# A change to a kernel

A Trainium2 kernel in raw Bass for eight cores. Each change is traced through the code before it is run; then its result is given, and at the end why.

## The inputs

From the reference program:

~~~python
kernel_name = 'mk_sandwich_d1_jaxref_1024_9bad88'
def setup_inputs(seed: int = 0):
    np.random.seed(seed)
    _w = jnp.asarray
    def _L0_attn_setup():
        import jax, jax.numpy as jnp
        import numpy as np
        B, S, D = (4, 2048, 1024)
        DK, DV = (1024, 1024)
        key = jax.random.key(seed)
        ks = jax.random.split(key, 5)
        x = jax.random.normal(ks[0], (B, S, D), dtype=jnp.float32)
        scale = 1.0 / np.sqrt(D)
        Wq = jax.random.normal(ks[1], (D, DK), dtype=jnp.float32) * scale
        Wk = jax.random.normal(ks[2], (D, DK), dtype=jnp.float32) * scale
        Wv = jax.random.normal(ks[3], (D, DV), dtype=jnp.float32) * scale
        Wo = jax.random.normal(ks[4], (DV, DV), dtype=jnp.float32) * (1.0 / np.sqrt(DV))
        return {'x': x, 'Wq': Wq, 'Wk': Wk, 'Wv': Wv, 'Wo': Wo}
    _L0_attn_in = _L0_attn_setup()
    def _L0_ffn_setup():
        import jax, jax.numpy as jnp
        import numpy as np
        GROUP = 16
        EPS = 1e-05
        def _dequant(q, scale):
            w = q.astype(jnp.float32) / 7.5 - 1.0
            return w * jnp.repeat(scale, GROUP, axis=1)
        def _qlora_linear(x, q, scale, bias, la, lb):
            w = _dequant(q, scale)
            base = jnp.einsum('btd,od->bto', x, w) + bias
            lora = jnp.einsum('btr,or->bto', jnp.einsum('btd,rd->btr', x, la), lb)
            return base + lora
        def _layernorm(x, g, b):
            mu = jnp.mean(x, axis=-1, keepdims=True)
            var = jnp.mean(jnp.square(x - mu), axis=-1, keepdims=True)
            return (x - mu) * jax.lax.rsqrt(var + EPS) * g + b
        key = jax.random.key(seed)
        ks = jax.random.split(key, 6)
        D, R, B, T = (1024, 32, 8, 4096)
        x = jax.random.normal(ks[0], (B, T, D), dtype=jnp.float32)
        qweights = jax.random.randint(ks[1], (6, D, D), 0, 16, dtype=jnp.int32)
        scales = jax.random.uniform(ks[2], (6, D, D // GROUP), dtype=jnp.float32)
        biases = jax.random.normal(ks[3], (6, D), dtype=jnp.float32) * 0.02
        lora_a = jax.random.normal(ks[4], (6, R, D), dtype=jnp.float32) * 0.02
        lora_b = jax.random.normal(ks[5], (6, D, R), dtype=jnp.float32) * 0.02
        ln_gamma = jnp.ones((3, D), dtype=jnp.float32)
        ln_beta = jnp.zeros((3, D), dtype=jnp.float32)
        return {'x': x, 'qweights': qweights, 'scales': scales, 'biases': biases, 'lora_a': lora_a, 'lora_b': lora_b, 'ln_gamma': ln_gamma, 'ln_beta': ln_beta}
    _L0_ffn_in = _L0_ffn_setup()
    _d = {
        "L0_attn_x": _L0_attn_in["x"],
        "L0_attn_Wq": _L0_attn_in["Wq"],
        "L0_attn_Wk": _L0_attn_in["Wk"],
        "L0_attn_Wv": _L0_attn_in["Wv"],
        "L0_attn_Wo": _L0_attn_in["Wo"],
        "L0_ffn_qweights": _L0_ffn_in["qweights"],
        "L0_ffn_scales": _L0_ffn_in["scales"],
        "L0_ffn_biases": _L0_ffn_in["biases"],
        "L0_ffn_lora_a": _L0_ffn_in["lora_a"],
        "L0_ffn_lora_b": _L0_ffn_in["lora_b"],
        "L0_ffn_ln_gamma": _L0_ffn_in["ln_gamma"],
        "L0_ffn_ln_beta": _L0_ffn_in["ln_beta"],
    }
    _x0 = _d["L0_attn_x"]
    _d["L0_attn_x"] = jax.random.normal(jax.random.fold_in(jax.random.key(seed), 1), (8, 4096, 1024), dtype=_x0.dtype)
    del _x0
    return _d
~~~

## The kernel

This version passes the check below. Parts that the changes do not touch are left out, as marked.

~~~python
import numpy as np
import ml_dtypes
import concourse.bass as bass
import concourse.mybir as mybir
from concourse.bass_utils import run_bass_kernel_spmd
from contextlib import ExitStack
F32 = mybir.dt.float32
BF16 = mybir.dt.bfloat16
I32 = mybir.dt.int32
AF = mybir.ActivationFunctionType
ALU = mybir.AluOpType
AX = mybir.AxisListType
D = 1024
NJ = 8
R = 32
NL = 6
EPS = 1e-5
NEG = -1.0e30
LNEXP = "natural_log_exp_and_others"
GELU = "gelu_and_others"
LE = 8
LT = 9
LV = 10
LA = 8
def build(S):
    NT = S // 128
    NG = S // 512
    NP = NG // 2
    nc = bass.Bass("TRN2", target_bir_lowering=False)
    x_h = nc.dram_tensor("x", [S, D], F32, kind="ExternalInput").ap()
    wqT_h = nc.dram_tensor("wqT", [D, D], F32, kind="ExternalInput").ap()
    wkT_h = nc.dram_tensor("wkT", [D, D], F32, kind="ExternalInput").ap()
    wvT_h = nc.dram_tensor("wvT", [D, D], F32, kind="ExternalInput").ap()
    wo_h = nc.dram_tensor("wo", [D, D], F32, kind="ExternalInput").ap()
    qwT_h = nc.dram_tensor("qwT", [NL, D, D], I32, kind="ExternalInput").ap()
    scT_h = nc.dram_tensor("scT", [NL, 64, D], F32, kind="ExternalInput").ap()
    la_h = nc.dram_tensor("la", [NL, R, D], F32, kind="ExternalInput").ap()
    lbT_h = nc.dram_tensor("lbT", [NL, R, D], F32, kind="ExternalInput").ap()
    brow_h = nc.dram_tensor("brow", [NL, 1, D], F32, kind="ExternalInput").ap()
    bcol_h = nc.dram_tensor("bcol", [128, NL * NJ], F32, kind="ExternalInput").ap()
    gcol_h = nc.dram_tensor("gcol", [128, 3 * NJ], F32, kind="ExternalInput").ap()
    tcol_h = nc.dram_tensor("tcol", [128, 3 * NJ], F32, kind="ExternalInput").ap()
    idb_h = nc.dram_tensor("idb", [128, 128], BF16, kind="ExternalInput").ap()
    mk_h = nc.dram_tensor("mk", [128, 128], BF16, kind="ExternalInput").ap()
    out_h = nc.dram_tensor("out", [S, D], F32, kind="ExternalOutput").ap()
    x2s = nc.dram_tensor("x2s", [S, D], F32, kind="Internal").ap()
    h0s = nc.dram_tensor("h0s", [NT, 128, D], BF16, kind="Internal").ap()
    wfs = nc.dram_tensor("wfs", [NL * NJ, 128, D], BF16, kind="Internal").ap()
# ... lines 49 to 57 left out
    NK = len(tile_of)
    NSTEP = NK + LV + 5
    ends_at = {final[n] + LV: n for n in range(NT)}
    def grp(n):
        return (NT - 1 - n) // 4
    def new_group(s):
        return s < NK and chunk_of[s] == 0 and (NT - 1 - tile_of[s]) % 4 == 3
    PS0 = final[3] + LV + 4
    prep_at = {PS0 + 2 * q: q for q in range(NL * NJ)}
    pq_wvo, pq_m, pq_qp, pq_qk, pq_lw = {}, {}, {}, {}, {}
    pt_xa, pt_p, pt_x2 = {}, {}, {}
    u = 0
    for m in range(3, NJ):
        for h in range(2):
# ... lines 72 to 75 left out
            pq_m[m, h] = u
            u += 1
    y = 0
    for tt in range(NT):
        pt_xa[tt] = y
        y += 1
    for s in range(NSTEP):
        if new_group(s):
            for m in range(NJ):
# ... lines 85 to 93 left out
            for h in range(2):
                pq_lw[prep_at[s], h] = u
                u += 1
        if s - 4 in ends_at:
            pt_x2[ends_at[s - 4]] = y
            y += 1
    NPQ, NPT = u, y
    def c1(g, b, e):
        return 8 * ((g * 3 + b) * 2 + e)
    def c2(g, b, e):
        return 8 * ((g * 2 + b) * 2 + e)
    def ring1(g, b, e, m):
        return 80 * g + 32 * b + 8 * e + m
    def ring2(g, b, e, m):
        return 80 * g + 32 * b + 16 + 8 * e + m
    def cf(g, e, t):
        return (g * 2 + e) * 4 + t
    def ln_ffn(g, b, e):
        return 3 * NT + 14 * g + 2 * b + e + 1
    def ln_before(g, b, e):
        if b == 0 and e == 0:
            return ln_ffn(g - 1, 2, 1)
        return ln_ffn(g, b, e) - 1
    OUTER = ExitStack()
    EO = OUTER.enter_context
    def sem(name):
        return EO(nc.semaphore(name))
    with OUTER:
        d_const, d_cols = sem("d_const"), sem("d_cols")
        d_x = [sem("d_x%d" % i) for i in range(4)]
        d_w = [sem("d_w%d" % i) for i in range(4)]
        d_b1 = sem("d_b1")
        d_xr = [sem("d_xr%d" % i) for i in range(3)]
        d_x2 = [sem("d_x2%d" % i) for i in range(3)]
        d_h0 = [sem("d_h0%d" % i) for i in range(2)]
        d_qw = [sem("d_qw%d" % i) for i in range(2)]
# ... lines 130 to 136 left out
        v_set, v_bn, v_sa, v_xn, v_pq, v_vp = (sem(n) for n in ("v_set", "v_bn", "v_sa", "v_xn", "v_pq", "v_vp"))
        v_b1, v_nm, v_er, v_s1, v_x2, v_s2, v_x2n = (sem(n) for n in (
            "v_b1", "v_nm", "v_er", "v_s1", "v_x2", "v_s2", "v_x2n"))
        v_wv, v_mw, v_ws = (sem(n) for n in ("v_wv", "v_mw", "v_ws"))
        v_sq, v_z, v_h, v_lo, v_mv, v_s3 = (sem(n) for n in ("v_sq", "v_z", "v_h", "v_lo", "v_mv", "v_s3"))
        a_wc, a_ln, a_rs, a_pt, a_vp, a_exp = (sem(n) for n in ("a_wc", "a_ln", "a_rs", "a_pt", "a_vp", "a_exp"))
# ... lines 143 to 145 left out
        p_pq, p_pt, p_vp, p_av = (sem(n) for n in ("p_pq", "p_pt", "p_vp", "p_av"))
        p_wv, p_l1, p_var, p_l2, p_f = (sem(n) for n in ("p_wv", "p_l1", "p_var", "p_l2", "p_f"))
        ident = EO(nc.sbuf_tensor("ident", [128, 128], BF16))
        maskn = EO(nc.sbuf_tensor("maskn", [128, 128], BF16))
        onesm = EO(nc.sbuf_tensor("onesm", [128, 128], BF16))
        bcol = EO(nc.sbuf_tensor("bcol_sb", [128, NL * NJ], F32))
        gcol = EO(nc.sbuf_tensor("gcol_sb", [128, 3 * NJ], F32))
        tcol = EO(nc.sbuf_tensor("tcol_sb", [128, 3 * NJ], F32))
        b1c = EO(nc.sbuf_tensor("b1c", [128, 3 * NJ], F32))
        bsum = EO(nc.sbuf_tensor("bsum", [128, 4], F32))
        epst = EO(nc.sbuf_tensor("epst", [128, 1], F32))
        zero = EO(nc.sbuf_tensor("zero", [128, 1], F32))
        bn = EO(nc.sbuf_tensor("bn", [128, 4 * 12], F32))
        mva = EO(nc.sbuf_tensor("mva", [128, 4 * 2], F32))
        mv1 = EO(nc.sbuf_tensor("mv1", [128, 4 * 2], F32))
        mv2 = EO(nc.sbuf_tensor("mv2", [128, 4 * 2], F32))
        lnc = EO(nc.sbuf_tensor("lnc", [128, 4], F32))
        rsa = EO(nc.sbuf_tensor("rsa", [128, 4], F32))
        rs1 = EO(nc.sbuf_tensor("rs1", [128, 4], F32))
        mr1 = EO(nc.sbuf_tensor("mr1", [128, 4], F32))
        rs2 = EO(nc.sbuf_tensor("rs2", [128, 4], F32))
        rt = EO(nc.sbuf_tensor("rt", [128, 4], F32))
        er = EO(nc.sbuf_tensor("er", [128, 4], F32))
        vv = EO(nc.sbuf_tensor("vv", [128, 4], F32))
        wsum = EO(nc.sbuf_tensor("wsum", [128, 4], F32))
        nmw = EO(nc.sbuf_tensor("nmw", [128, 2], F32))
        nmf = EO(nc.sbuf_tensor("nmf", [128, 4], F32))
        mx = EO(nc.sbuf_tensor("mx", [128, NT * NJ], F32))
        nmx = EO(nc.sbuf_tensor("nmx", [128, NT], F32))
        rsum = EO(nc.sbuf_tensor("rsum", [128, NT * NJ], F32))
        def views(*specs):
            made = []
            for group in specs[:-1]:
                with ExitStack() as tmp:
                    made += [tmp.enter_context(nc.sbuf_tensor(nm, [128, ne], ty)) for nm, ne, ty in group]
            return made + [EO(nc.sbuf_tensor(nm, [128, ne], ty)) for nm, ne, ty in specs[-1]]
        hTfA, RK0 = views([("hTfA", 4096, F32)], [("RK0", 8192, BF16)])
        RK = [RK0] + [EO(nc.sbuf_tensor("RK%d" % c, [128, 8192], BF16)) for c in range(1, NG - 1)]
# ... lines 184 to 194 left out
        wst, gTA, gTB, qT, pr, ptr, x2n = views(
            [("wst", 4096, F32)], [("gTA", 4096, BF16), ("gTB", 4096, BF16)],
            [("qT", 4096, BF16), ("pr", 2048, BF16), ("ptr", 1024, BF16), ("x2n", 1024, BF16)])
        loB, xtB, xr = views([("loB", 4096, BF16), ("xtB", 2048, F32)], [("xr", 4096, F32)])
        yB = xr
        xn, rsB, lnv, x2nT = views([("xn", 2048, BF16)], [("rsB", 512, F32), ("lnv", 512, F32)],
                                   [("x2nT", 2048, BF16)])
        b1row, lab = views([("b1row", 1024, F32)], [("lab", 2048, BF16)])
        qwt, wbf = (qwt0, qwt1), (wst0, wst1)
        W = [RK[NG - 2 - l] for l in range(NL)]
        WVT, WOB, WQT, WKT = RK[4], RK[5], RK[6], RK[7]
# ... lines 206 to 209 left out
        PQf = EO(nc.psum_tensor("PQf", [128, 1024], F32))
        AV0 = EO(nc.psum_tensor("AV0", [128, 1024], F32))
        AV1 = EO(nc.psum_tensor("AV1", [128, 1024], F32))
        with ExitStack() as tmp:
            PTf = tmp.enter_context(nc.psum_tensor("PTf", [128, 1024], F32))
        PT0 = EO(nc.psum_tensor("PT0", [128, 1024], BF16))
        PT1 = EO(nc.psum_tensor("PT1", [128, 1024], BF16))
        PT, AV, FP = (PT0, PT1), (AV0, AV1), (AV1, PTf, PQf)
        PQ = (PQf[:, 0:512], PQf[:, 512:1024])
        LIN = (PQ[0], PQ[1], AV0[:, 0:512])
        SIX = (PQ[0], PQ[1], AV0[:, 0:512], AV0[:, 512:1024], AV1[:, 0:512], AV1[:, 512:1024])
        VAR = AV0[:, 512:1024]
        def sl(t, i, n):
            return t[:, i * n:(i + 1) * n]
        def col(t, n):
            return t[:, n % 4:n % 4 + 1]
        def xnT(c, j):
            return RK[c][:, j * 512:(j + 1) * 512]
        def val(c, b, h):
            return RK[c][:, 4096 + b * 1024 + h * 512:4096 + b * 1024 + (h + 1) * 512]
        def wt(t, j, m):
            return t[:, j * 1024 + m * 128:j * 1024 + (m + 1) * 128]
        def hb(e, j):
            return hTb[e][:].rearrange("p (s j t) -> p j s t", s=4, j=NJ)[:, j]
        def t4(ap):
            return ap.rearrange("p (s t) -> p s t", s=4)
        with nc.Block() as block:
            @block.sync
            def _(q):
                q.dma_start(out=ident[:], in_=idb_h).then_inc(d_const, 16)
                q.dma_start(out=maskn[:], in_=mk_h).then_inc(d_const, 16)
                for k in range(32):
                    half, j = divmod(k // 2, NJ)
                    if k >= 4:
                        q.wait_ge(a_wc, k - 3)
                    q.dma_start(out=sl(wst, k % 4, 1024),
                                in_=wsrc[2 * half + k % 2][j * 128:(j + 1) * 128, :]).then_inc(d_w[k % 4], 16)
                    if k == 20:
                        q.dma_start(out=bcol[:], in_=bcol_h).then_inc(d_cols, 16)
                        q.dma_start(out=gcol[:], in_=gcol_h).then_inc(d_cols, 16)
                        q.dma_start(out=tcol[:], in_=tcol_h).then_inc(d_cols, 16)
                for b in range(3):
                    if b:
                        q.wait_ge(v_b1, b)
                    q.dma_start(out=b1row[:], in_=brow_h[2 * b].broadcast_to([128, 1024])).then_inc(d_b1, 16)
                def load_x(n):
                    i = NT - 1 - n
                    q.dma_start(out=sl(xr, n % 3, 1024),
                                in_=x_h[i * 128:(i + 1) * 128, :]).then_inc(d_xr[n % 3], 16)
                def store_h0(n):
                    q.wait_ge(a_pt, pt_x2[n] + 1)
                    q.dma_start(out=h0s[NT - 1 - n], in_=sl(x2nT, n % 2, 1024)).then_inc(d_h0[n % 2], 16)
                q.wait_ge(v_xn, NT)
                for n in range(3):
                    load_x(n)
                for n in range(NT):
                    i = NT - 1 - n
                    q.wait_ge(v_x2, n + 1)
                    q.dma_start(out=x2s[i * 128:(i + 1) * 128, :],
                                in_=sl(xr, n % 3, 1024)).then_inc(d_x2[n % 3], 16)
                    if n >= 1:
                        store_h0(n - 1)
                        if n + 2 < NT:
                            q.wait_ge(d_x2[(n - 1) % 3], 16 * ((n - 1) // 3 + 1))
                            q.wait_ge(v_x2n, n)
                            load_x(n + 2)
                    if n >= 8 and n % 4 == 0:
                        l = n // 4 - 2
                        q.wait_ge(p_av, final[n - 1] + 1)
                        for i2 in range(2):
                            q.wait_ge(d_ws[i2], 16 * 4 * (l + 1))
                        q.dma_start(out=W[l][:].rearrange("p (j o) -> p j o", j=NJ),
                                    in_=wfs[l * NJ:(l + 1) * NJ].rearrange("j p o -> p j o")).then_inc(d_wl[l], 16)
                store_h0(NT - 1)
                def load_h(g, e):
                    c = NG - 1 - 2 * g - e
                    if g == 0:
                        q.wait_ge(a_exp, NK)
                        q.wait_ge(p_pq, NPQ)
                    else:
                        q.wait_ge(p_f, cf(g - 1, e, 3) + 1)
                    for i2 in range(2):
                        q.wait_ge(d_h0[i2], 16 * (2 * (2 * g + e + 1)))
                    q.dma_start(out=hTb[e][:].rearrange("p (s f) -> p s f", s=4),
                                in_=h0s[4 * c:4 * c + 4].rearrange("s p f -> p s f")).then_inc(d_hb[e], 16)
                def load_x2(g, e, t):
                    row0 = (NG - 1 - 2 * g - e) * 512 + t * 128
                    if t < 2:
                        q.wait_ge(a_g, c1(g, 2, e) + 8)
                    else:
                        q.wait_ge(d_out[e][t % 2], 16 * (2 * g + 1))
                    q.dma_start(out=sl(xt[e], t % 2, 1024), in_=x2s[row0:row0 + 128, :]).then_inc(d_xt[e][t % 2], 16)
# ... lines 302 to 317 left out
            def _(g):
                def load_q(k):
                    l, j = divmod(k, NJ)
                    g.dma_start(out=qwt[k % 2][:], in_=qwT_h[l, j * 128:(j + 1) * 128, :]).then_inc(d_qw[k % 2], 16)
                def load_s(k, h):
                    l, j = divmod(k, NJ)
                    g.dma_start(out=sl(sct, h, 512), in_=scT_h[l, j * 8:(j + 1) * 8, h * 512:(h + 1) * 512]
                                .unsqueeze(1).broadcast_to([8, 16, 512])).then_inc(d_sc[h], 16)
                def store_w(k):
                    g.wait_ge(v_ws, k + 1)
                    g.dma_start(out=wfs[k], in_=wbf[k % 2][:]).then_inc(d_ws[k % 2], 16)
                def load_lab(l):
                    g.dma_start(out=lab[0:R, 0:1024], in_=la_h[l]).then_inc(d_lab, 16)
                    g.dma_start(out=lab[0:R, 1024:2048], in_=lbT_h[l]).then_inc(d_lab, 16)
                g.wait_ge(p_av, final[3] + 1)
                load_q(0)
                load_s(0, 0)
                load_s(0, 1)
                load_q(1)
                load_lab(0)
                for k in range(NL * NJ):
                    tw = qwt[k % 2][:].bitcast(F32)
                    g.wait_ge(d_qw[k % 2], 16 * (k // 2 + 1))
                    g.tensor_scalar(out=tw, in0=qwt[k % 2][:], scalar1=1.0 / 7.5, scalar2=-1.0, op0=ALU.mult,
                                    op1=ALU.add).then_inc(g_tw, 1)
                    g.wait_ge(g_tw, 3 * k + 1)
                    for h in range(2):
                        g.wait_ge(d_sc[h], 16 * (k + 1))
                        th = sl(tw, h, 512)
                        g.tensor_tensor(out=th, in0=th, in1=sl(sct, h, 512), op=ALU.mult).then_inc(g_tw, 1)
                        if k + 1 < NL * NJ:
                            g.wait_ge(g_tw, 3 * k + 2 + h)
                            load_s(k + 1, h)
                    if k:
                        store_w(k - 1)
                        if k + 1 < NL * NJ:
                            load_q(k + 1)
                    if k % NJ == NJ - 1 and k + 1 < NL * NJ:
                        g.wait_ge(p_pq, pq_lw[k, 1] + 1)
                        load_lab(k // NJ + 1)
                store_w(NL * NJ - 1)
                for gg in range(NP):
                    for e in range(2):
                        for t in range(4):
                            row0 = (NG - 1 - 2 * gg - e) * 512 + t * 128
                            f = cf(gg, e, t)
                            dst = sl(xt[e], t % 2, 1024)
                            g.wait_ge(a_fo, f + 1)
                            g.wait_ge(d_xt[e][t % 2], 16 * (2 * gg + t // 2 + 1))
                            g.tensor_tensor(out=dst, in0=sl(hTf[e], t, 1024), in1=dst, op=ALU.add).then_inc(g_o, 1)
                            g.wait_ge(g_o, f + 1)
                            g.dma_start(out=out_h[row0:row0 + 128, :], in_=dst).then_inc(d_out[e][t % 2], 16)
                for e in range(2):
                    for i in range(2):
                        g.wait_ge(d_out[e][i], 16 * 2 * NP)
            @block.tensor
            def _(t):
                def pq(u):
                    if u >= 2:
                        t.wait_ge(v_pq, u - 1)
                    return PQ[u % 2]
                def pt(y):
                    if y >= 2:
                        t.wait_ge(a_pt, y - 1)
                    return PT[y % 2]
                def product(a, b, places):
                    t.wait_ge(v_wv, 2)
                    for m in range(NJ):
                        for h in range(2):
                            if (m, h) not in places:
                                continue
                            bank = pq(places[m, h])
                            for j in range(NJ):
                                mm = t.matmul(bank, lhsT=wt(a, j, m),
                                              rhs=b[:, j * 1024 + h * 512:j * 1024 + (h + 1) * 512],
                                              start=(j == 0), stop=(j == NJ - 1))
                            mm.then_inc(p_pq, 1)
                t.wait_ge(d_const, 32)
                for j in range(NJ):
                    t.wait_ge(a_wc, 2 * j + 2)
                    for o in range(6):
# ... lines 399 to 401 left out
                        if j == NJ - 1:
                            mm.then_inc(p_wv, 1)
                for tt in range(NT + LA):
                    if tt == LA:
# ... lines 406 to 408 left out
                        product(WQT, WKT, pq_m)
                    if tt >= LA:
                        k = tt - LA
                        t.wait_ge(a_pt, pt_xa[k] + 1)
                        t.wait_ge(v_pq, pq_wvo[NJ - 1, 1] + 1)
                        for h in range(2):
                            if k >= 2:
# ... lines 416 to 418 left out
                            for j in range(NJ):
                                mm = t.matmul(AV[k % 2][:, h * 512:(h + 1) * 512],
                                              lhsT=RK[k // 4][:, j * 512 + (k % 4) * 128:j * 512 + (k % 4 + 1) * 128],
                                              rhs=wvo[:, j * 1024 + h * 512:j * 1024 + (h + 1) * 512],
                                              start=(j == 0), stop=(j == NJ - 1))
                            mm.then_inc(p_vp, 1)
                    if 1 <= tt <= NT:
                        k = tt - 1
                        bank = pt(pt_xa[k])
                        t.wait_ge(v_xn, k + 1)
                        for j in range(NJ):
                            mm = t.transpose(sl(bank, j, 128), xn[:, (k % 2) * 1024 + j * 128:(k % 2) * 1024 + (j + 1) * 128],
                                             ident[:])
                        mm.then_inc(p_pt, 1)
                t.wait_ge(v_vp, NT)
                t.wait_ge(a_vp, NT)
                for s in range(NSTEP):
                    if new_group(s):
                        c = grp(tile_of[s])
                        t.wait_ge(v_pq, pq_m[NJ - 1, 1] + 1)
                        for m in range(NJ):
                            bank = pq(pq_qp[c, m])
                            for j in range(NJ):
                                mm = t.matmul(bank, lhsT=wt(MM, j, m), rhs=xnT(c, j),
                                              start=(j == 0), stop=(j == NJ - 1))
                            mm.then_inc(p_pq, 1)
                    if s < NK:
                        n, c, w = tile_of[s], chunk_of[s], width[s]
# ... lines 447 to 449 left out
                        for m in range(NJ):
# ... lines 451 to 454 left out
                            if m == 0 and c == i // 4:
                                t.matmul(bank[:, (w - 1) * 128:w * 128], lhsT=ident[:], rhs=maskn[:],
                                         start=False, stop=False)
                        mm.then_inc(p_pq, 1)
                    if 0 <= s - LT < NK:
                        k = s - LT
                        bank = pt(pt_p[k])
                        t.wait_ge(a_exp, k + 1)
                        for b in range(width[k]):
                            mm = t.transpose(sl(bank, b, 128), pr[:, (k % 4) * 512 + b * 128:(k % 4) * 512 + (b + 1) * 128],
                                             ident[:])
                        mm.then_inc(p_pt, 1)
                    if 0 <= s - LV < NK:
                        k = s - LV
                        n, c, w = tile_of[k], chunk_of[k], width[k]
                        t.wait_ge(a_pt, pt_p[k] + 1)
                        if c == 0 and n >= 2:
                            t.wait_ge(a_lnb, n - 1)
                        for b in range(w):
                            for h in range(2):
                                mm = t.matmul(AV[n % 2][:, h * 512:(h + 1) * 512],
                                              lhsT=ptr[:, (k % 2) * 512 + b * 128:(k % 2) * 512 + (b + 1) * 128],
                                              rhs=val(c, b, h), start=(c == 0 and b == 0),
                                              stop=(k == final[n] and b == w - 1))
                        mm.then_inc(p_av, 1)
                    if s in prep_at:
                        k = prep_at[s]
# ... lines 482 to 484 left out
                            t.matmul(bank, lhsT=lab[0:R, (k % NJ) * 128:(k % NJ + 1) * 128],
                                     rhs=lab[0:R, 1024 + h * 512:1024 + (h + 1) * 512],
                                     start=True, stop=True).then_inc(p_pq, 1)
                    if s - 4 in ends_at:
                        n = ends_at[s - 4]
                        bank = pt(pt_x2[n])
                        t.wait_ge(v_x2n, n + 1)
                        for j in range(NJ):
                            mm = t.transpose(sl(bank, j, 128), sl(x2n, j, 128), ident[:])
                        mm.then_inc(p_pt, 1)
                def free1(u):
                    if u < 3:
                        t.wait_ge(v_pq, NPQ)
                        t.wait_ge(a_lnb, NT)
                        return
                    gg, r0 = divmod(u - 3, 80)
                    b, r0 = divmod(r0, 32)
                    second, r0 = divmod(r0, 16)
                    e, m = divmod(r0, 8)
                    if second:
                        t.wait_ge(v_h, c2(gg, b, e) + m + 1)
                    else:
                        t.wait_ge(a_y, c1(gg, b, e) + m + 1)
                def variance(g, b, e, m):
                    k = c1(g, b, e)
                    t.wait_ge(v_sq, k + m + 1)
                    if m == 0 and k:
                        t.wait_ge(a_ln, ln_before(g, b, e))
                    mm = t.matmul(VAR, lhsT=onesm[:], rhs=sl(gT[e], m, 512), start=(m == 0), stop=(m == NJ - 1))
                    if m == NJ - 1:
                        mm.then_inc(p_var, 1)
                def lin1(g, b, e, before):
                    wl = W[2 * b]
# ... lines 518 to 522 left out
                    for m in range(NJ):
                        u = ring1(g, b, e, m)
                        free1(u)
                        for j in range(NJ):
                            if b and m == 0:
                                t.wait_ge(a_hb, c2(g, b - 1, e) + j + 1)
                            mm = t.matmul(LIN[u % 3], lhsT=wt(wl, j, m), rhs=hb(e, j),
                                          start=(j == 0), stop=(j == NJ - 1))
                        mm.then_inc(p_l1, 1)
                        if m < 2 and before is not None:
                            variance(*before, 6 + m)
# ... lines 534 to 549 left out
                def last(g, e, before):
                    t.wait_ge(d_wl[5], 16)
                    for ss in range(4):
# ... lines 553 to 560 left out
                        for h in range(2):
# ... lines 562 to 570 left out
                            for o in range(4 * h, 4 * h + 4):
# ... lines 572 to 576 left out
                                mm = t.matmul(dst, lhsT=loS[e][:, o * 512 + ss * 128:o * 512 + (ss + 1) * 128],
                                              rhs=ident[:], start=False, stop=(o == 4 * h + 3))
                        mm.then_inc(p_f, 1)
                for g in range(NP):
                    for b in range(3):
# ... lines 582 to 590 left out
            def _(v):
                n_bn = 0
                def stats(k, src0, src1, mv):
                    nonlocal n_bn
                    b0 = (k % 4) * 12
                    v.bn_stats(out=bn[:, b0:b0 + 6], in_=src0).then_inc(v_bn, 1)
                    v.bn_stats(out=bn[:, b0 + 6:b0 + 12], in_=src1).then_inc(v_bn, 1)
                    n_bn += 2
                    v.wait_ge(v_bn, n_bn)
                    return v.bn_aggr(out=mv[:, (k % 4) * 2:(k % 4) * 2 + 2], in_=bn[:, b0:b0 + 12])
# ... lines 601 to 603 left out
                def xnorm(tt):
                    v.wait_ge(a_rs, tt + 1)
                    if tt >= 2:
                        v.wait_ge(p_pt, pt_xa[tt - 2] + 1)
                    k = tt % 4
                    v.tensor_scalar(out=sl(xn, tt % 2, 1024), in0=sl(xr, k, 1024), scalar1=mva[:, 2 * k:2 * k + 1],
                                    scalar2=col(rsa, tt), op0=ALU.subtract, op1=ALU.mult).then_inc(v_xn, 1)
                for o in range(6):
                    v.wait_ge(p_wv, o + 1)
                    v.tensor_copy(out=wvo[:, o * 512:(o + 1) * 512], in_=SIX[o]).then_inc(v_wv, 1)
                for tt in range(NT + LA):
# ... lines 615 to 640 left out
                    if tt >= NT and tt - NT < 3:
                        b = tt - NT
                        v.wait_ge(d_b1, 16 * (b + 1))
                        v.tensor_reduce(out=bsum[:, b:b + 1], in_=b1row[:], axis=AX.X, op=ALU.add,
                                        negate=True).then_inc(v_b1, 1)
                v.wait_ge(d_cols, 48)
                v.wait_ge(v_b1, 3)
                for b in range(3):
                    v.scalar_tensor_tensor(out=sl(b1c, b, NJ), in0=bsum[:, b:b + 1].broadcast_to([128, NJ]),
                                           scalar=1.0 / 1024.0, in1=sl(bcol, 2 * b, NJ), op0=ALU.mult,
                                           op1=ALU.add).then_inc(v_b1, 1)
                for s in range(NSTEP):
                    if new_group(s):
# ... lines 654 to 697 left out
                    if s - 3 in ends_at:
                        n = ends_at[s - 3]
                        k = n % 4
                        v.wait_ge(a_rs2, n + 1)
                        if n >= 1:
                            v.wait_ge(p_pt, pt_x2[n - 1] + 1)
                        v.tensor_scalar(out=x2n[:], in0=sl(xr, n % 3, 1024), scalar1=mv2[:, 2 * k:2 * k + 1],
                                        scalar2=col(rs2, n), op0=ALU.subtract, op1=ALU.mult).then_inc(v_x2n, 1)
                    if s in prep_at:
                        k = prep_at[s]
# ... lines 708 to 712 left out
                        for h in range(2):
# ... lines 714 to 721 left out
                            else:
                                mm = v.scalar_tensor_tensor(out=wbf[k % 2][:, h * 512:(h + 1) * 512], in0=th,
                                                            scalar=1.0, in1=PQ[u % 2],
                                                            op0=ALU.mult, op1=ALU.add)
                                mm.then_inc(v_pq, 1)
                        if l % 2 == 0:
                            kc = 8 * (l // 2) + k % NJ
# ... lines 729 to 738 left out
                def square(g, b, e, m):
                    v.wait_ge(a_y, c1(g, b, e) + m + 1)
                    if m == 0:
# ... lines 742 to 745 left out
                        else:
                            v.wait_ge(a_pt, NPT)
                            v.wait_ge(p_av, NK)
                            v.wait_ge(p_pt, NPT)
                    ya = sl(yS[e], m, 512)
                    v.tensor_tensor(out=sl(gT[e], m, 512), in0=ya, in1=ya, op=ALU.mult).then_inc(v_sq, 1)
                def scaled(g, b, e, j):
                    ya = sl(yS[e], j, 512)
                    v.wait_ge(a_rstd, c1(g, b, e) // 8 + 1)
                    v.tensor_tensor(out=ya, in0=ya, in1=rstd[e][:], op=ALU.mult).then_inc(v_z, 1)
                def update(g, b, e, m):
                    u = ring2(g, b, e, m)
                    v.wait_ge(p_l2, c2(g, b, e) + m + 1)
                    dst = t4(sl(hTf[e], m, 512))
                    if b == 0 and m == 0 and g:
                        v.wait_ge(g_o, cf(g - 1, e, 3) + 1)
                    v.scalar_tensor_tensor(out=dst, in0=t4(LIN[u % 3]), scalar=bcol[:, (2 * b + 1) * NJ + m:(2 * b + 1) * NJ + m + 1],
                                           in1=(hb(e, m) if b == 0 else dst), op0=ALU.add, op1=ALU.add).then_inc(v_h, 1)
                def rest(g, e, j):
                    v.wait_ge(a_g, c1(g, 2, e) + j // 2 + 1)
                    v.wait_ge(a_hb, c2(g, 1, e) + j + 1)
                    v.scalar_tensor_tensor(out=t4(sl(loS[e], j, 512)), in0=t4(sl(hTf[e], j, 512)),
                                           scalar=bcol[:, 5 * NJ + j:5 * NJ + j + 1], in1=hb(e, j),
                                           op0=ALU.add, op1=ALU.subtract).then_inc(v_lo, 1)
                def row_stats(g, e, ss):
                    f = cf(g, e, ss)
                    k = f % 4
                    bank = FP[f % 3]
                    v.wait_ge(p_f, f + 1)
                    if f >= 4:
                        v.wait_ge(a_fo, f - 3)
                    stats(f, bank[:, 0:512], bank[:, 512:1024], mv2).then_inc(v_mv, 1)
                    v.wait_ge(v_mv, f + 1)
                    v.tensor_scalar(out=col(nmf, f), in0=mv2[:, 2 * k:2 * k + 1], scalar1=-1.0, scalar2=None,
                                    op0=ALU.mult).then_inc(v_s3, 1)
                share = (0, 0, 1, 2, 1, 2, 1, 1)
                def scale_some(g, b, e, m):
                    j0 = sum(share[:m])
                    for j in range(j0, j0 + share[m]):
                        scaled(g, b, e, j)
# ... lines 786 to 810 left out
            def _(a):
                n_ln = 0
                def rstd_of(var, bias, dst):
                    nonlocal n_ln
                    lc = lnc[:, n_ln % 2:n_ln % 2 + 1]
                    n_ln += 1
                    a.activation(out=lc, in_=var, func=AF.Ln, bias=bias, scale=1.0).then_inc(a_ln, 1)
                    a.wait_ge(a_ln, n_ln)
                    return a.activation(out=dst, in_=lc, func=AF.Exp, bias=zero[:], scale=-0.5)
                def load_x(tt):
                    k = tt % 4
                    a.dma_start(out=sl(xr, k, 1024), in_=x_h[tt * 128:(tt + 1) * 128, :]).then_inc(d_x[k], 16)
                def cast(k):
                    half, j = divmod(k // 2, NJ)
                    a.wait_ge(d_w[k % 4], 16 * (k // 4 + 1))
                    a.copy(out=sl(wdst[2 * half + k % 2], j, 1024), in_=sl(wst, k % 4, 1024)).then_inc(a_wc, 1)
                a.preload_act_table_set(LNEXP)
                for k in range(12):
# ... lines 829 to 834 left out
                for tt in range(NT + LA):
# ... lines 836 to 842 left out
                    if tt >= LA:
                        k = tt - LA
                        a.wait_ge(p_vp, 2 * k + 1)
                        a.copy(out=val(k // 4, k % 4, 0), in_=AV[k % 2][:, 0:512]).then_inc(a_vp, 1)
                    if 1 <= tt <= NT:
                        k = tt - 1
                        y = pt_xa[k]
                        a.wait_ge(p_pt, y + 1)
                        a.copy(out=RK[k // 4][:, 0:4096].rearrange("p (j t) -> p j t", j=NJ)[:, :, (k % 4) * 128:(k % 4 + 1) * 128],
                               in_=PT[y % 2][:].rearrange("p (j t) -> p j t", j=NJ)).then_inc(a_pt, 1)
                        if k + 4 < NT:
                            a.wait_ge(v_xn, k + 1)
                            load_x(k + 4)
                for s in range(NSTEP):
                    if 0 <= s - LE < NK:
                        k = s - LE
                        n, c, w = tile_of[k], chunk_of[k], width[k]
                        a.wait_ge(v_nm, n + 1)
                        if k >= 4:
                            a.wait_ge(p_pt, pt_p[k - 4] + 1)
                        a.activation(out=pr[:, (k % 4) * 512:(k % 4) * 512 + w * 128],
                                     in_=SR[:, (k % 9) * 512:(k % 9) * 512 + w * 128], func=AF.Exp,
                                     bias=nmx[:, n:n + 1], scale=1.0,
                                     accum_out=rsum[:, n * NJ + c:n * NJ + c + 1]).then_inc(a_exp, 1)
                    if 0 <= s - LT < NK:
                        k = s - LT
                        y = pt_p[k]
                        w = width[k]
                        a.wait_ge(p_pt, y + 1)
                        if k >= 2:
                            a.wait_ge(p_av, k - 1)
                        a.copy(out=ptr[:, (k % 2) * 512:(k % 2) * 512 + w * 128],
                               in_=PT[y % 2][:, 0:w * 128]).then_inc(a_pt, 1)
                    if s - 1 in ends_at:
                        n = ends_at[s - 1]
# ... lines 878 to 888 left out
                        k = n % 4
                        a.wait_ge(v_s2, n + 1)
                        rstd_of(mv2[:, 2 * k + 1:2 * k + 2], epst[:], col(rs2, n)).then_inc(a_rs2, 1)
                    if s - 4 in ends_at:
                        n = ends_at[s - 4]
                        y = pt_x2[n]
                        a.wait_ge(p_pt, y + 1)
                        if n >= 2:
                            a.wait_ge(d_h0[n % 2], 16 * (n // 2))
                        a.copy(out=sl(x2nT, n % 2, 1024), in_=PT[y % 2][:]).then_inc(a_pt, 1)
                def take(g, b, e, m):
                    u = ring1(g, b, e, m)
                    a.wait_ge(p_l1, c1(g, b, e) + m + 1)
                    if b == 0 and m == 0:
                        if g:
                            a.wait_ge(p_f, cf(g - 1, e, 3) + 1)
                            for i in range(2):
                                a.wait_ge(d_out[e][i], 16 * 2 * g)
                        elif e == 0:
                            a.wait_ge(v_b1, 6)
                            a.wait_ge(p_pq, NPQ)
                        else:
                            a.wait_ge(v_x2n, NT)
                            for i in range(3):
                                a.wait_ge(d_x2[i], 16 * ((NT - 1 - i) // 3 + 1))
                    a.activation(out=sl(yS[e], m, 512), in_=LIN[u % 3], func=AF.Identity,
                                 bias=b1c[:, b * NJ + m:b * NJ + m + 1], scale=1.0).then_inc(a_y, 1)
                def deviation(g, b, e):
                    nonlocal n_ln
                    k = c1(g, b, e) // 8
                    if k == 0:
                        for i in range(2):
                            a.wait_ge(d_h0[i], 16 * (NT // 2))
                    a.preload_act_table_set(LNEXP)
                    a.wait_ge(p_var, k + 1)
# ... lines 924 to 928 left out
                def gelu(g, b, e, j):
                    a.wait_ge(v_z, c1(g, b, e) + j + 1)
                    a.activation(out=sl(gT[e], j, 512), in_=sl(yS[e], j, 512), func=AF.Gelu,
                                 scale=gcol[:, b * NJ + j:b * NJ + j + 1],
                                 bias=tcol[:, b * NJ + j:b * NJ + j + 1]).then_inc(a_g, 1)
                def round_h(g, b, e, m):
                    a.wait_ge(v_h, c2(g, b, e) + m + 1)
                    a.copy(out=hb(e, m), in_=t4(sl(hTf[e], m, 512))).then_inc(a_hb, 1)
                def row_out(g, e, ss):
                    f = cf(g, e, ss)
                    k = f % 4
                    a.wait_ge(v_s3, f + 1)
                    rstd_of(mv2[:, 2 * k + 1:2 * k + 2], epst[:], col(rs1, f)).then_inc(a_rs1, 1)
                    a.wait_ge(a_rs1, NT + 2 * f + 1)
                    a.activation(out=col(mr1, f), in_=col(nmf, f), func=AF.Copy, scale=col(rs1, f)).then_inc(a_rs1, 1)
                    a.wait_ge(a_rs1, NT + 2 * f + 2)
                    a.wait_ge(v_lo, 8 * (2 * g + e) + 8)
                    a.activation(out=sl(hTf[e], ss, 1024), in_=FP[f % 3][:], func=AF.Identity,
                                 scale=col(rs1, f), bias=col(mr1, f)).then_inc(a_fo, 1)
                share = (0, 0, 1, 2, 1, 2, 1, 1)
                def gelu_some(g, b, e, m):
                    j0 = sum(share[:m])
                    for j in range(j0, j0 + share[m]):
                        gelu(g, b, e, j)
# ... lines 953 to 978 left out
def _cols(v):
    k = v.shape[0]
    return np.ascontiguousarray(v.reshape(k, 8, 128).transpose(2, 0, 1).reshape(128, k * 8), np.float32)
# ... lines 982 to 1009 left out
~~~

## The check

Each version is built for the chip and then run in the instruction-level simulator with its race detector on. The run must end, and the outputs must be finite and agree with the reference within bounds. A version can fail by a data race, a semaphore race, a deadlock, NaN or inf, wrong values, a read of memory that it has not written, or a refusal by the build. The simulator fills memory that was never written with NaN and refuses most reads of bytes that still belong to an earlier tile.

## Change 1, to the kernel above

~~~diff
--- before.py
+++ after.py
@@ -65,7 +65,7 @@
     PS0 = final[3] + LV + 4
     prep_at = {PS0 + 2 * q: q for q in range(NL * NJ)}
     pq_wvo, pq_m, pq_qp, pq_qk, pq_lw = {}, {}, {}, {}, {}
-    pt_xa, pt_p, pt_x2 = {}, {}, {}
+    pt_p = {}
     u = 0
     for m in range(3, NJ):
         for h in range(2):
@@ -76,9 +76,6 @@
             pq_m[m, h] = u
             u += 1
     y = 0
-    for tt in range(NT):
-        pt_xa[tt] = y
-        y += 1
     for s in range(NSTEP):
         if new_group(s):
             for m in range(NJ):
@@ -94,9 +91,6 @@
             for h in range(2):
                 pq_lw[prep_at[s], h] = u
                 u += 1
-        if s - 4 in ends_at:
-            pt_x2[ends_at[s - 4]] = y
-            y += 1
     NPQ, NPT = u, y
     def c1(g, b, e):
         return 8 * ((g * 3 + b) * 2 + e)
@@ -123,6 +117,8 @@
         d_x = [sem("d_x%d" % i) for i in range(4)]
         d_w = [sem("d_w%d" % i) for i in range(4)]
         d_b1 = sem("d_b1")
+        d_ta = [sem("d_ta%d" % i) for i in range(2)]
+        d_tb = [sem("d_tb%d" % i) for i in range(2)]
         d_xr = [sem("d_xr%d" % i) for i in range(3)]
         d_x2 = [sem("d_x2%d" % i) for i in range(3)]
         d_h0 = [sem("d_h0%d" % i) for i in range(2)]
@@ -238,7 +234,16 @@
             def _(q):
                 q.dma_start(out=ident[:], in_=idb_h).then_inc(d_const, 16)
                 q.dma_start(out=maskn[:], in_=mk_h).then_inc(d_const, 16)
+                def turn_x(tt):
+                    q.wait_ge(v_xn, tt + 1)
+                    if tt >= 2:
+                        q.wait_ge(d_ta[tt % 2], 16 * (tt // 2))
+                    q.dma_start_transpose(
+                        out=RK[tt // 4][:, 0:4096].rearrange("p (j t) -> p j t", j=NJ)[:, :, (tt % 4) * 128:(tt % 4 + 1) * 128],
+                        in_=sl(xn, tt % 2, 1024)).then_inc(d_ta[tt % 2], 16)
                 for k in range(32):
+                    if k >= 20 and k % 2 == 0:
+                        turn_x((k - 20) // 2)
                     half, j = divmod(k // 2, NJ)
                     if k >= 4:
                         q.wait_ge(a_wc, k - 3)
@@ -248,18 +253,26 @@
                         q.dma_start(out=bcol[:], in_=bcol_h).then_inc(d_cols, 16)
                         q.dma_start(out=gcol[:], in_=gcol_h).then_inc(d_cols, 16)
                         q.dma_start(out=tcol[:], in_=tcol_h).then_inc(d_cols, 16)
-                for b in range(3):
-                    if b:
-                        q.wait_ge(v_b1, b)
-                    q.dma_start(out=b1row[:], in_=brow_h[2 * b].broadcast_to([128, 1024])).then_inc(d_b1, 16)
                 def load_x(n):
                     i = NT - 1 - n
                     q.dma_start(out=sl(xr, n % 3, 1024),
                                 in_=x_h[i * 128:(i + 1) * 128, :]).then_inc(d_xr[n % 3], 16)
+                def turn_h(n):
+                    q.wait_ge(v_x2n, n + 1)
+                    if n >= 2:
+                        q.wait_ge(d_h0[n % 2], 16 * (n // 2))
+                    q.dma_start_transpose(out=sl(x2nT, n % 2, 1024).rearrange("p (j t) -> p j t", j=NJ),
+                                          in_=x2n[:]).then_inc(d_tb[n % 2], 16)
                 def store_h0(n):
-                    q.wait_ge(a_pt, pt_x2[n] + 1)
+                    q.wait_ge(d_tb[n % 2], 16 * (n // 2 + 1))
                     q.dma_start(out=h0s[NT - 1 - n], in_=sl(x2nT, n % 2, 1024)).then_inc(d_h0[n % 2], 16)
-                q.wait_ge(v_xn, NT)
+                for tt in range(6, NT):
+                    turn_x(tt)
+                    if tt == 28:
+                        q.dma_start(out=b1row[:], in_=brow_h[0].broadcast_to([128, 1024])).then_inc(d_b1, 16)
+                for b in range(1, 3):
+                    q.wait_ge(v_b1, b)
+                    q.dma_start(out=b1row[:], in_=brow_h[2 * b].broadcast_to([128, 1024])).then_inc(d_b1, 16)
                 for n in range(3):
                     load_x(n)
                 for n in range(NT):
@@ -268,11 +281,12 @@
                     q.dma_start(out=x2s[i * 128:(i + 1) * 128, :],
                                 in_=sl(xr, n % 3, 1024)).then_inc(d_x2[n % 3], 16)
                     if n >= 1:
-                        store_h0(n - 1)
+                        turn_h(n - 1)
                         if n + 2 < NT:
                             q.wait_ge(d_x2[(n - 1) % 3], 16 * ((n - 1) // 3 + 1))
-                            q.wait_ge(v_x2n, n)
                             load_x(n + 2)
+                    if n >= 2:
+                        store_h0(n - 2)
                     if n >= 8 and n % 4 == 0:
                         l = n // 4 - 2
                         q.wait_ge(p_av, final[n - 1] + 1)
@@ -280,6 +294,8 @@
                             q.wait_ge(d_ws[i2], 16 * 4 * (l + 1))
                         q.dma_start(out=W[l][:].rearrange("p (j o) -> p j o", j=NJ),
                                     in_=wfs[l * NJ:(l + 1) * NJ].rearrange("j p o -> p j o")).then_inc(d_wl[l], 16)
+                turn_h(NT - 1)
+                store_h0(NT - 2)
                 store_h0(NT - 1)
                 def load_h(g, e):
                     c = NG - 1 - 2 * g - e
@@ -409,7 +425,7 @@
                         product(WQT, WKT, pq_m)
                     if tt >= LA:
                         k = tt - LA
-                        t.wait_ge(a_pt, pt_xa[k] + 1)
+                        t.wait_ge(d_ta[k % 2], 16 * (k // 2 + 1))
                         t.wait_ge(v_pq, pq_wvo[NJ - 1, 1] + 1)
                         for h in range(2):
                             if k >= 2:
@@ -422,14 +438,6 @@
                                               rhs=wvo[:, j * 1024 + h * 512:j * 1024 + (h + 1) * 512],
                                               start=(j == 0), stop=(j == NJ - 1))
                             mm.then_inc(p_vp, 1)
-                    if 1 <= tt <= NT:
-                        k = tt - 1
-                        bank = pt(pt_xa[k])
-                        t.wait_ge(v_xn, k + 1)
-                        for j in range(NJ):
-                            mm = t.transpose(sl(bank, j, 128), xn[:, (k % 2) * 1024 + j * 128:(k % 2) * 1024 + (j + 1) * 128],
-                                             ident[:])
-                        mm.then_inc(p_pt, 1)
                 t.wait_ge(v_vp, NT)
                 t.wait_ge(a_vp, NT)
                 for s in range(NSTEP):
@@ -485,13 +493,6 @@
                             t.matmul(bank, lhsT=lab[0:R, (k % NJ) * 128:(k % NJ + 1) * 128],
                                      rhs=lab[0:R, 1024 + h * 512:1024 + (h + 1) * 512],
                                      start=True, stop=True).then_inc(p_pq, 1)
-                    if s - 4 in ends_at:
-                        n = ends_at[s - 4]
-                        bank = pt(pt_x2[n])
-                        t.wait_ge(v_x2n, n + 1)
-                        for j in range(NJ):
-                            mm = t.transpose(sl(bank, j, 128), sl(x2n, j, 128), ident[:])
-                        mm.then_inc(p_pt, 1)
                 def free1(u):
                     if u < 3:
                         t.wait_ge(v_pq, NPQ)
@@ -604,7 +605,7 @@
                 def xnorm(tt):
                     v.wait_ge(a_rs, tt + 1)
                     if tt >= 2:
-                        v.wait_ge(p_pt, pt_xa[tt - 2] + 1)
+                        v.wait_ge(d_ta[tt % 2], 16 * (tt // 2))
                     k = tt % 4
                     v.tensor_scalar(out=sl(xn, tt % 2, 1024), in0=sl(xr, k, 1024), scalar1=mva[:, 2 * k:2 * k + 1],
                                     scalar2=col(rsa, tt), op0=ALU.subtract, op1=ALU.mult).then_inc(v_xn, 1)
@@ -700,7 +701,7 @@
                         k = n % 4
                         v.wait_ge(a_rs2, n + 1)
                         if n >= 1:
-                            v.wait_ge(p_pt, pt_x2[n - 1] + 1)
+                            v.wait_ge(d_tb[(n - 1) % 2], 16 * ((n - 1) // 2 + 1))
                         v.tensor_scalar(out=x2n[:], in0=sl(xr, n % 3, 1024), scalar1=mv2[:, 2 * k:2 * k + 1],
                                         scalar2=col(rs2, n), op0=ALU.subtract, op1=ALU.mult).then_inc(v_x2n, 1)
                     if s in prep_at:
@@ -844,15 +845,9 @@
                         k = tt - LA
                         a.wait_ge(p_vp, 2 * k + 1)
                         a.copy(out=val(k // 4, k % 4, 0), in_=AV[k % 2][:, 0:512]).then_inc(a_vp, 1)
-                    if 1 <= tt <= NT:
-                        k = tt - 1
-                        y = pt_xa[k]
-                        a.wait_ge(p_pt, y + 1)
-                        a.copy(out=RK[k // 4][:, 0:4096].rearrange("p (j t) -> p j t", j=NJ)[:, :, (k % 4) * 128:(k % 4 + 1) * 128],
-                               in_=PT[y % 2][:].rearrange("p (j t) -> p j t", j=NJ)).then_inc(a_pt, 1)
-                        if k + 4 < NT:
-                            a.wait_ge(v_xn, k + 1)
-                            load_x(k + 4)
+                    if 1 <= tt and tt + 3 < NT:
+                        a.wait_ge(v_xn, tt)
+                        load_x(tt + 3)
                 for s in range(NSTEP):
                     if 0 <= s - LE < NK:
                         k = s - LE
@@ -889,13 +884,6 @@
                         k = n % 4
                         a.wait_ge(v_s2, n + 1)
                         rstd_of(mv2[:, 2 * k + 1:2 * k + 2], epst[:], col(rs2, n)).then_inc(a_rs2, 1)
-                    if s - 4 in ends_at:
-                        n = ends_at[s - 4]
-                        y = pt_x2[n]
-                        a.wait_ge(p_pt, y + 1)
-                        if n >= 2:
-                            a.wait_ge(d_h0[n % 2], 16 * (n // 2))
-                        a.copy(out=sl(x2nT, n % 2, 1024), in_=PT[y % 2][:]).then_inc(a_pt, 1)
                 def take(g, b, e, m):
                     u = ring1(g, b, e, m)
                     a.wait_ge(p_l1, c1(g, b, e) + m + 1)
~~~

### Trace

1. Diff in order.
 - Tables: `pt_xa` and `pt_x2` go, leaving only `pt_p` numbering the PT ring. `NPT` shrinks.
 - Semaphores: `d_ta[2]` and `d_tb[2]` are added.
 - Sync, start: `turn_x` reads `xn` and writes RK[tt//4] columns. It is called at k=20,22,..,30 and then for tt=6..31. The `b1row` loads move.
 - Sync, tile loop: `turn_h` reads `x2n` and writes `x2nT`. `store_h0` lags one more tile and `v_x2n` moves into `turn_h`.
 - PE: vp waits on `d_ta`; both transpose blocks go.
 - Vector: `xnorm` and the x2n write wait on `d_ta`/`d_tb`.
 - Scalar: both copies out of PT go; `load_x(tt + 3)` stays.

2. Sizes: S=4096 gives NT=32, NG=8, NP=4. `xn` has two slots of 1024 bf16 and `xr` four slots of 1024 fp32. No buffer is added.

3. Are the transposing DMAs legal? Both are on sync, which is HWDGE; both sides are SBUF, bf16, 128 partitions. The destination `[128, 8, 128]` starts at (tt%4)*256 bytes, a multiple of 32. The Trainium skill's DMA page asks for HWDGE, an SBUF destination, a 2-byte dtype, partitions in multiples of 16 and 32-byte alignment; all hold. It also warns that two transposing streams corrupt each other; here sync is the only one printed. Required mapping: out[p,j,t] = in[t, 128j+p], the natural reading of a [128,1024] input turned into 8 blocks. How the builder maps a three-dimensional output is not shown, so a residual doubt stays.

4. `xn` slots. xnorm(2) waits `d_ta[0] >= 16`, turn_x(0) complete; xnorm(3) waits `d_ta[1] >= 16`; xnorm(31) waits `d_ta[1] >= 240`, turn_x(29), the 15th on that semaphore. `turn_x(tt)` waits the same value before issuing, so each semaphore has one DMA in flight and full counts are used. No ambiguous count.

5. Can the early sync waits lock up? turn_x(0) precedes weight load 20. It needs `v_xn >= 1`, and Vector first needs `p_wv` 6, hence 16 casts. Loads up to 19 are already issued. turn_x(5) precedes load 30. PE's product of the second half's weights comes at tt==16; xnorm(5) is much earlier, and its `d_ta` dependency is turn_x(3), issued before load 26. The Scalar casts inside the tt loop are in left-out lines. A rate of two casts per tt after 16 works: cast 20 falls at tt=2, after rstd(0). The exact placement is not printed, so no cycle can be shown there.

6. RK aliasing: WVT=RK[4], WOB=RK[5], WQT=RK[6], WKT=RK[7]. Formerly PE program order put transpose 16 behind the products. Does anything still hold turn_x(16) off RK[4]? It needs `v_xn >= 17`. PE issues the product of WVT and WOB at tt==LA=8 before its first vp matmul (that of WQT and WKT comes at tt==16), and PE cannot run past two PQ results without `v_pq`. vp itself waits `v_pq, pq_wvo[NJ - 1, 1] + 1`. Vector's own evacuation lines are left out, but Vector must drain the `pq_wvo` results before `v_vp` work can follow in its tt loop, well ahead of xnorm(16). That gives PE product → p_pq → Vector → v_xn → sync. The same chain covers RK[5] to RK[7].

7. Reads of the transposed x: vp k waits `d_ta[k % 2] >= 16*(k//2+1)`: k=0 16, k=17 144, k=31 256. The q and score matmuls come later on PE, after all 32 waits. Each byte has a completed writer.

8. `xr` prefetch: formerly k=tt-1 loaded k+4 after `v_xn >= k+1`; now tt+3 after `v_xn >= tt`: tt=1 loads 4 after xnorm(0), tt=28 loads 31 after xnorm(27). The removed `wait_ge(v_xn, NT)` is replaced by turn_x(31), which waits 32 before `load_x(0)`. Closed.

9. `b1row`: block 0 is issued after turn_x(28); blocks 1 and 2 after `v_b1` 1 and 2. Vector waits 16, 32, 48 from tt=32 on, and block 0 does not depend on those. Each overwrite follows its reduction.

10. x2n and x2nT. x2n(n) waits turn_h(n-1): n=1 `d_tb[0] >= 16`, n=2 `d_tb[1] >= 16`, n=31 `d_tb[0] >= 256`. turn_h(n) is issued in iteration n+1; for n=2 it waits `d_h0[0] >= 16`, store 0, issued in iteration 2. The tail calls turn_h(31), then stores 30 and 31; store 29 was in iteration 31. All 32 stores occur. `load_x(n+2)` still follows `v_x2n >= n`, now inside turn_h(n-1).

11. New coupling: x2n(n) on Vector now waits for sync, and sync may stand at a W load. In iteration 8 it needs 8 prepared chunks; the last is at step final[3]+LV+18. x2n(9), first blocked through turn_h(8), is at final[3]+40+LV+3. In iteration 28 chunk 47 is at final[3]+LV+98, while x2n(29) is at final[3]+110+LV+3. Gpsimd's stores depend on v_ws, p_pq and loads, with no direct wait on sync. `p_av final[n-1]` lies earlier too. No cycle.

12. x2nT shares bytes with `xn`. Could turn_h(0) overtake turn_x(30)? It waits `v_x2n >= 1`, downstream of attention, which follows PE's waits on both `d_ta` at 256. Ordered. Later rsB and lnv writes lie behind `deviation`'s wait for all h0 stores (partly left out).

13. x2n shares bytes with the tail of gTB: 2048+1024 elements precede it, so squares m=6,7 of e=1 overwrite it. `p_pt NPT` used to cover its last read; now `p_pt` only covers pr. Is turn_h(31) still reading? Sync passes `store_h0(31)`, which waits `d_tb[1] >= 256`, before issuing any load_h. PE's lin1 consumes that load (its `d_hb` wait is in partly left-out lin1), then p_l1, take, a_y and square's `wait_ge(a_y, ...)`. Ordered by that longer route.

14. PT ring: producers and copies are now only `pt_p`, one each per k, so `y-1`, `a_pt` and `p_pt` counts agree. NPT=NK matches both totals. The old first x copies left no other count behind in printed lines; a leftover `pt_xa` in a hidden line cannot be judged.

15. Forecast: no printed access lacks an order. The riskiest is gTB over `x2n`, closed by `q.wait_ge(d_tb[n % 2], 16 * (n // 2 + 1))` before load_h. The remaining risks are the builder's treatment of the 3-D transpose output and the hidden cast schedule. A pass is expected.

Verdict before the run: it passes the check (chance of passing: 72 in 100).

### Result

The version passed the check. It also gave the right result on a Trainium2 chip.

## Why change 1 passed

A near version deadlocked:

~~~text
DeadlockException: Deadlock detected!
simulate(): machine quiescent with 5 timeline(s) still parked — deadlock:
  Core 0: DVE waits for ACT, ACT waits for DVE.
  Core 0: DVE is stuck at I-11591 (EventSemaphore, just before kernel.py:596): d_x0 (Sem102) is 16 and must be >= 32. ACT I-15276 (DMACopy, kernel.py:822) would add 16, but comes 9 instructions after I-15267, where ACT is stuck; 6 more instructions would add to it.
  Core 0: ACT is stuck at I-15267 (EventSemaphore, just before kernel.py:817): v_sa (Sem148) is 4 and must be >= 5. DVE I-11595 (BNStatsAggregate, kernel.py:600) would add 1, but comes 4 instructions after I-11591, where DVE is stuck; 27 more instructions would add to it.
[cut]
~~~

From that version to this one:

~~~diff
--- before.py
+++ after.py
@@ -254,8 +254,4 @@
                         q.dma_start(out=gcol[:], in_=gcol_h).then_inc(d_cols, 16)
                         q.dma_start(out=tcol[:], in_=tcol_h).then_inc(d_cols, 16)
-                for b in range(3):
-                    if b:
-                        q.wait_ge(v_b1, b)
-                    q.dma_start(out=b1row[:], in_=brow_h[2 * b].broadcast_to([128, 1024])).then_inc(d_b1, 16)
                 def load_x(n):
                     i = NT - 1 - n
@@ -273,4 +269,9 @@
                 for tt in range(6, NT):
                     turn_x(tt)
+                    if tt == 28:
+                        q.dma_start(out=b1row[:], in_=brow_h[0].broadcast_to([128, 1024])).then_inc(d_b1, 16)
+                for b in range(1, 3):
+                    q.wait_ge(v_b1, b)
+                    q.dma_start(out=b1row[:], in_=brow_h[2 * b].broadcast_to([128, 1024])).then_inc(d_b1, 16)
                 for n in range(3):
                     load_x(n)
@@ -845,7 +846,7 @@
                         a.wait_ge(p_vp, 2 * k + 1)
                         a.copy(out=val(k // 4, k % 4, 0), in_=AV[k % 2][:, 0:512]).then_inc(a_vp, 1)
-                    if 4 <= tt < NT:
-                        a.wait_ge(v_xn, tt - 3)
-                        load_x(tt)
+                    if 1 <= tt and tt + 3 < NT:
+                        a.wait_ge(v_xn, tt)
+                        load_x(tt + 3)
                 for s in range(NSTEP):
                     if 0 <= s - LE < NK:
~~~

The riskiest place is the rerouted prefetch on Scalar. `load_x(tt + 3)` now stands under `if 1 <= tt and tt + 3 < NT`, so tile 4 is asked for at tt=1, after `a.wait_ge(v_xn, tt)` shows xnorm(0) has read slot 0.

The near version asked for it at tt=4, with `load_x(tt)`. Its message fits that: Vector waits for `d_x0` at 32, the second load of slot 0, while Scalar, 9 instructions before that load, waits for `v_sa` at 5, which Vector gives only after the tile's stats. The instructions between are partly left out, but the message names both sides.

The other differing lines remove a second likely cycle, not run alone: near, sync waited `v_b1` 1 before `turn_x(6)`; Vector raises `v_b1` only from tt=32, after xnorm(8) has waited `d_ta[0]` 64, which is turn_x(6). Now block 0 is loaded after turn_x(28), and the `v_b1` waits follow turn_x(31).

The deciding rule comes from the code: an engine's wait must not precede, on its own queue, the instruction that the wait's supplier needs. The overwrites hold too: x2n is rewritten only after `d_tb`, and xn only after `d_ta`, each at full counts, as the Trainium skill's DMA page requires.

The trace in hindsight. The forecast was right. Steps 4, 10 and 13 carried it: full `d_ta` and `d_tb` counts before each rewrite. Step 8 tested only whether slot (tt+3)%4 was free, not whether the load comes early enough for Scalar's own later `v_sa` wait, which is where the near version stopped. Step 9 likewise checked `b1row` overwrites, and said block 0 "does not depend on those", without naming the cycle through `turn_x(6)`. Step 5's cast schedule, step 6's Vector evacuation order and step 11's `tile_of` order rested on left-out lines. The simulator pass settles step 3's mapping and step 5's schedule there; the correct chip result settles the 3-D transpose on that run.

To carry over. When copies are moved off an engine and its prefetches stay behind, check that each load is issued before the same engine waits for a result computed from that load, as well as after the slot is free. When waits move on a queue that now feeds another engine, check the same for that queue.
